# A change to a kernel

A Trainium2 kernel in raw Bass. Each change is traced through the code before it is run; then its result is given, and at the end why.

## The inputs

From the reference program:

~~~python
kernel_name = 'mk_seq_preln_d2_jaxref_r8_25b8b1'
~~~

The reference program's inputs, by name, type and shape:

~~~text
L0_attn_x: float32 [8, 512, 128]
L0_attn_Wq: float32 [128, 128]
L0_attn_bq: float32 [128]
L0_attn_Wk: float32 [128, 128]
L0_attn_bk: float32 [128]
L0_attn_Wv: float32 [128, 128]
L0_attn_bv: float32 [128]
L0_attn_W1: float32 [128, 128]
L0_attn_b1: float32 [128]
L0_attn_W2: float32 [512, 128]
L0_attn_b2: float32 [512]
L0_attn_W3: float32 [128, 512]
L0_attn_b3: float32 [128]
L0_ffn_W_r: float32 [128, 128]
L0_ffn_W_k: float32 [128, 128]
L0_ffn_W_v: float32 [128, 128]
L0_ffn_mu_r: float32 [128]
L0_ffn_mu_k: float32 [128]
L1_attn_ln1_g: float32 [128]
L1_attn_ln1_b: float32 [128]
L1_attn_wq: float32 [128, 128]
L1_attn_wk: float32 [128, 128]
L1_attn_wv: float32 [128, 128]
L1_attn_wo: float32 [128, 128]
L1_attn_ln2_g: float32 [128]
L1_attn_ln2_b: float32 [128]
L1_attn_cms_w1: float32 [3, 128, 512]
L1_attn_cms_b1: float32 [3, 512]
L1_attn_cms_w2: float32 [3, 512, 128]
L1_attn_cms_b2: float32 [3, 128]
L1_ffn_integration_weight: float32 [128]
L1_ffn_mu: float32 [128]
L1_ffn_router_w1: float32 [128, 32]
L1_ffn_router_b1: float32 [32]
L1_ffn_router_w2: float32 [32, 8]
L1_ffn_router_b2: float32 [8]
L1_ffn_halt_w1: float32 [128, 32]
L1_ffn_halt_b1: float32 [32]
L1_ffn_halt_w2: float32 [32, 1]
L1_ffn_halt_b2: float32 [1]
L1_ffn_expert_w1: float32 [8, 256, 64]
L1_ffn_expert_b1: float32 [8, 64]
L1_ffn_expert_w2: float32 [8, 64, 384]
L1_ffn_expert_b2: float32 [8, 384]
L1_ffn_shared_w1: float32 [256, 64]
L1_ffn_shared_b1: float32 [64]
L1_ffn_shared_w2: float32 [64, 384]
L1_ffn_shared_b2: float32 [384]
L1_ffn_shared_weight: float32 []
L1_ffn_refine_w1: float32 [128, 256]
L1_ffn_refine_b1: float32 [256]
L1_ffn_refine_w2: float32 [256, 128]
L1_ffn_refine_b2: float32 [128]
~~~

## The kernel

This version passes the check below. Parts that the changes do not touch are left out, as marked.

~~~python
import numpy as np
import concourse.bass as bass
from concourse import mybir
from contextlib import ExitStack
F32 = mybir.dt.float32
F32R = mybir.dt.float32r
BF16 = mybir.dt.bfloat16
U32 = mybir.dt.uint32
I32 = mybir.dt.int32
ALU = mybir.AluOpType
ACT = mybir.ActivationFunctionType
AXX = mybir.AxisListType.X
P = 128
SEQ = 512
NSEQ = 8
TILES = SEQ // P
NT = NSEQ * TILES
HEADS, HD = 16, 8
LEVELS = 3
HC = 4
EXPERTS = 8
EHID = 64
HHID = 32
LN_EPS = 1e-5
# ... lines 25 to 38 left out
PASSES = ((0, 0), (1, 0), (0, 1))
def columns(table):
    at, out = 0, {}
# ... lines 42 to 56 left out
k_sw p_set z_fill
r_xn r_y r_xa r_tr r_xT r_h r_g r_l r_v r_th r_one
so_oh so_pf so_v so_pos
sc0 sc1 g_in0 g_in1 g_in2 g_in3 y_out0 y_out1
xs0 xs1 xs2 xs3 wa0 wa1 wa2 wa3 w_second
p_t p_h p_q a_x a_g a_t a_l v_b v_ab v_c v_el v_up
# ... lines 63 to 68 stand in the diff
Z_FILLS = 16
GROUPS = []
for _h, _it in PHASES:
    GROUPS += [("S", _h, _it, _i) for _i in range(HSEQ)] + [("E", _h, _it, _i) for _i in range(TILES_H // TILES)]
# ... lines 73 to 82 left out
EXP_G = [g for g in range(NG) if GROUPS[g][0] == "E"]
# ... lines 84 to 86 left out
AHEAD = 3
# ... lines 88 to 93 left out
for _t in range(-AHEAD, NSEQ + 1):
    if _t >= 1:
# ... lines 96 to 102 stand in the diff
    end = [("T", s + 3)] if s + 3 < NG and turned_in(s + 3) and s + 3 not in held else []
    if s + 1 in LATE_STARTS:
# ... lines 105 to 111 left out
def need(eng, sem, value):
    if not isinstance(value, int) or value > 0:
        eng.wait_ge(sem, value)
def settle(eng, S):
    eng.wait_ge(S["x_in0"], 16)
def pairs(eng, body):
    body(0)
    with eng.Fori(1, NSEQ // 2) as pair:
        body(pair * 2)
# ... lines 121 to 131 left out
def build(nc, x, early, late, experts, seconds, out):
    with ExitStack() as ctx:
        S = {n: ctx.enter_context(nc.semaphore(n)) for n in SEMAPHORES}
        def sb(name, shape, dt=F32):
            return ctx.enter_context(nc.sbuf_tensor(name, shape, dt))
        PS = ctx.enter_context(nc.psum_tensor("PS", [P, 8, 512], F32))
        X = sb("X", [P, NT, P])
        MV = sb("MV", [P, 2, NT, 2])
        RS = sb("RS", [P, 2, NT])
        SD = sb("SD", [P, NT])
        small = sb("small", [P, 512])
        WL = sb("WL", [P, LATE_N])
        KEEP_N, TEMP_N = 20350, 22200
        with nc.sbuf_tensor("KEEP_R", [P, KEEP_N], F32R) as KEEP_R, nc.sbuf_tensor("TEMP_R", [P, TEMP_N], F32R) as TEMP_R:
            pass
        KEEP = sb("KEEP", [P, KEEP_N])
        TEMP = sb("TEMP", [P, TEMP_N])
        LX = sb("LX", [P, 6 * SEQ + P + 2 * TILES_H])
        def cut(region, at):
            pos = [at]
            def take(*shape):
                n = int(np.prod(shape))
                ap = region[:, pos[0]:pos[0] + n]
                pos[0] += n
                assert pos[0] <= region.shape[1], (pos[0], region.shape)
                if len(shape) == 2:
                    ap = ap.rearrange("p (a b) -> p a b", a=shape[0])
                elif len(shape) == 4:
                    ap = ap.rearrange("p (a b c d) -> p a b c d", a=shape[0], b=shape[1], c=shape[2])
                elif len(shape) == 3:
                    ap = ap.rearrange("p (a b c) -> p a b c", a=shape[0], b=shape[1])
                return ap
            return take
        WE = TEMP[:, 0:EARLY_N]
        def we(name):
            a, z = EARLY_AT[name]
            return WE[:, a:z]
        def wl(name):
            a, z = LATE_AT[name]
            return WL[:, a:z]
# ... lines 172 to 175 left out
        v1 = sm(NT)
# ... lines 177 to 186 left out
        def tiles(ap, t):
            return ap[:, bass.ds(t * TILES, TILES)]
        def bc(ap, n=P):
            return ap.unsqueeze(2).to_broadcast([P, ap.shape[1], n])
        def rows(ap, n=TILES):
            return ap.unsqueeze(1).to_broadcast([P, n, ap.shape[1]])
# ... lines 193 to 199 left out
        on = ta(2, TILES, P)
# ... lines 201 to 222 left out
        d_G = kc3(2, HC * SEQ)
        kdr = cut(TEMP_R, EARLY_N)
        hTr = kdr(2, 2, SEQ)
        Gr = kdr(2, 2, HC * SEQ)
        CW_AT, CW_N = EARLY_AT["cw1"][0], LEVELS * 512 + (LEVELS - 1) * 512
        CWr = kdr(2, CW_N)
        kd = cut(KEEP, 0)
        Y1, YV2 = kd(NT, P), kd(NT, 2 * P)
        HS = kd(NSEQ, SEQ)
        G = KEEP[:, 3 * NT * P:3 * NT * P + 4 * SEQ].rearrange("p (s k d) -> p s k d", s=4, k=2)
        xTs = kd(2, 2, SEQ)
        hT = kd(3, SEQ)
        tx = cut(TEMP, 0)
        XS = tx(8, TILES, 2 * P)
        W1 = tx(4, TILES, 1 + 2 * EHID)
        EW2 = tx(EXPERTS * 384)
        TG = tx(4, TILES, 257)
        BC = tx(4, TILES, P)
        AB = [tx(2, SEQ), LX[:, 0:2 * SEQ].rearrange("p (a b) -> p a b", a=2)]
# ... lines 242 to 259 stand in the diff
        AS = so(NT)
        te = so(2, TILES_H).bitcast(I32)
        te2 = LX[:, 6 * SEQ + P:6 * SEQ + P + 2 * TILES_H].rearrange("p (a b) -> p a b", a=2).bitcast(I32)
        ixf = so(NT, 2)
        swc, hosw, nhosw, asw = so(1), so(1), so(1), so(1)
        rf = TEMP[:, 8192 + 16 * (1 + 2 * EHID):8192 + 16 * (1 + 2 * EHID) + 4 * SEQ].rearrange("p (a b) -> p a b", a=2)
        ot = TEMP[:, 8192 + 16 * (1 + 2 * EHID) + EXPERTS * 384:8192 + 16 * (1 + 2 * EHID) + EXPERTS * 384 + 2 * SEQ]\
            .rearrange("p (a j d) -> p a j d", a=2, j=TILES)
        X1d = [nc.dram_tensor(f"slots1_{h}", (TILES_H * P, P), F32, kind="Internal").ap() for h in (0, 1)]
        X2d = [nc.dram_tensor(f"slots2_{h}", (TILES_H * P, 2 * P), F32, kind="Internal").ap() for h in (0, 1)]
        Y1d = [nc.dram_tensor(f"moved1_{h}", (TILES_H * P, 2 * P), F32, kind="Internal").ap() for h in (0, 1)]
        Y2d = [nc.dram_tensor(f"moved2_{h}", (TILES_H * P, P), F32, kind="Internal").ap() for h in (0, 1)]
        SC = [S["sc0"], S["sc1"]]
# ... lines 273 to 278 left out
        def q_part(g, u, a, z):
            bank = q_bank(g, u)
# ... lines 281 to 297 left out
        def _(sp):
            for t in range(NSEQ // 2):
                sp.dma_start(X[:, 2 * t * TILES:2 * (t + 1) * TILES, :], x_in[t]).then_inc(S[f"x_in{t}"], 16)
            sp.dma_start(WE[:, FIRST_N:], early[:, FIRST_N:]).then_inc(S["w_early"], 16)
            sp.dma_start(WL[:, :], late).then_inc(S["w_late"], 16)
            sp.wait_ge(S["p_set"], 1)
            for d in (*X1d, *X2d):
                flat = d.rearrange("(p a) d -> p (a d)", p=P)
# ... lines 306 to 312 stand in the diff
                return nc.values_load_multi_w_load_instructions(row, engines=[mybir.EngineType.SP], min_val=0, max_val=(EXPERTS - 1) * P,
                                                                skip_runtime_bounds_check_because="clamped to the last expert")[1]
            def load_in(g):
# ... lines 316 to 322 stand in the diff
                if e >= 8:
                    sp.wait_ge(S["v_el"], EXP_G[e - 8] + 1)
                src = slot_rows((X1d if it == 1 else X2d)[h], i)
                sp.dma_start(XS[:, e % 8, :, 0:it * P], src).then_inc(XSL[e % 4], 16)
# ... lines 327 to 335 left out
            def store(g):
# ... lines 337 to 339 left out
                dst = slot_rows((Y1d if it == 1 else Y2d)[h], i)
# ... lines 341 to 358 left out
        def _(pool):
# ... lines 360 to 375 left out
            pool.tensor_copy(W2r[:, 0], we("w2")).then_inc(S["w_split"], 1)
            pool.wait_ge(S["w_split"], 1)
            pool.tensor_tensor(W2r[:, 1], we("w2"), W2r[:, 0].bitcast(F32), ALU.subtract).then_inc(S["w_split"], 1)
# ... lines 379 to 434 left out
            pool.tensor_copy(CWr[:, 0], flat).then_inc(S["w_split"], 1)
# ... lines 436 to 446 stand in the diff
                    pool.tensor_tensor(hTr[:, k, 1], d_hT[:, k], hTr[:, k, 0].bitcast(F32), ALU.subtract).then_inc(S["c3_h"], 1)
                for k in (0, 1):
                    t = b + k
                    pool.tensor_tensor(tiles(X, t), tiles(X, t), tiles(XP, t), ALU.add).then_inc(S["c3_xa"], 1)
# ... lines 451 to 478 stand in the diff
                w = (3 - it) * P
                src = (Y1d if it == 1 else Y2d)[h]
                need(pool, S["v_up"], 2 * (n - 3))
                for k in (0, 1):
# ... lines 483 to 498 stand in the diff
                pool.tensor_tensor(tiles(X, t), tiles(X, t), rows(fbiw), ALU.add).then_inc(S["d_xb"], 1)
            for ph, (h, it) in enumerate(PHASES):
                done = [g for g in EXP_G if g <= last_group(ph)]
                for a in (0, 1):
                    pool.wait_ge(YOUT[a], 16 * sum(g % 2 == a for g in done))
                for m in range(HT + 4):
# ... lines 505 to 510 left out
        def _(dve):
            def all_stats(t, k, src, n, done, total=None):
                total = done + t + 1 if total is None else total
                read, done_tiles = S[f"st_a{done // NSEQ}"], S["st_b"]
                for j in range(TILES):
                    last = dve.bn_stats(stat[:, k, j], src[:, bass.ds(t * TILES + j, 1), :].rearrange("p a d -> p (a d)"))
                last.then_inc(read, 1)
                settle(dve, S)
                dve.wait_ge(read, t + 1)
                for j in range(TILES):
                    last = dve.bn_aggr(mvt[:, k, j], stat[:, k, j])
                last.then_inc(done_tiles, 1)
                dve.wait_ge(done_tiles, total)
                dve.tensor_copy(tiles(MV[:, n], t), mvt[:, k]).then_inc(S["st_c"], 1)
            def finish_ln(n, count, done):
                dve.wait_ge(S["st_c"], done)
                dve.tensor_scalar(v1, MV[:, n, :, 1], LN_EPS, None, ALU.add).then_inc(S["ln_var"], 1)
# ... lines 528 to 530 left out
            half = NT // 2
# ... lines 532 to 626 left out
                dve.tensor_scalar(low, ratio[:, 1], LN_EPS, None, ALU.add).then_inc(S["ln_var"], 1)
# ... lines 628 to 698 left out
            dve.wait_ge(S["st_c"], 4 * NSEQ)
            dve.tensor_scalar(v1, MV[:, 1, :, 1], LN_EPS, None, ALU.add).then_inc(S["ln_var"], 1)
            dve.wait_ge(S["ln_sd"], 10)
            dve.reciprocal(RS[:, 1, :], SD[:, :]).then_inc(S["ln_rs"], 1)
            dve.wait_ge(S["k_sw"], 1)
# ... lines 704 to 771 stand in the diff
                dve.tensor_reduce(nte, cmpa, AXX, ALU.add).then_inc(S["so_v"], 1)
                dve.wait_ge(S["so_v"], z + 3)
                dve.tensor_tensor(cuma, rows(nte, 8), wl("upto").rearrange("p (a b) -> p a b", a=8), ALU.mult).then_inc(S["so_v"], 1)
                dve.wait_ge(S["so_v"], z + 4)
                dve.tensor_reduce(cumI, cuma, AXX, ALU.add).then_inc(S["so_v"], 1)
                dve.wait_ge(S["so_v"], z + 5)
# ... lines 778 to 784 stand in the diff
                dve.wait_ge(S["so_v"], z + 8)
                dve.tensor_tensor(picked, rank, hot, ALU.mult).then_inc(S["so_v"], 1)
                dve.wait_ge(S["so_v"], z + 9)
                dve.tensor_scalar(te2[:, h], tef, float(EXPERTS - 1), 384.0, ALU.min, ALU.mult)
                dve.tensor_scalar(te[:, h], tef, float(EXPERTS - 1), float(P), ALU.min, ALU.mult).then_inc(S["so_v"], 1)
                dve.wait_ge(S["so_v"], z + 10)
                dve.tensor_reduce(posf, picked, AXX, ALU.add).then_inc(S["so_v"], 1)
                dve.wait_ge(S["so_v"], z + 12)
                dve.tensor_copy(posu, posf).then_inc(S["so_v"], 1)
                dve.wait_ge(S["so_v"], z + 13)
                dve.tensor_scalar(pos_a, posu, 127, 2, ALU.bitwise_and, ALU.logical_shift_left)
                dve.tensor_scalar(pos_b, posu, 7, 3, ALU.logical_shift_right, ALU.bitwise_and)
                dve.tensor_scalar(pos_c, posu, 9, 9, ALU.logical_shift_right, ALU.logical_shift_left).then_inc(S["so_v"], 1)
                dve.wait_ge(S["so_v"], z + 14)
                dve.tensor_tensor(pos_a, pos_a, pos_b, ALU.bitwise_or).then_inc(S["so_v"], 1)
                dve.wait_ge(S["so_v"], z + 15)
# ... lines 801 to 819 stand in the diff
            dve.wait_ge(S["r_th"], 1)
# ... lines 821 to 828 stand in the diff
            def abs_b(g):
# ... lines 830 to 832 left out
            def elements(g):
# ... lines 834 to 840 left out
                if kind == "E":
# ... lines 842 to 847 stand in the diff
                dve.wait_ge(S["a_l"], 2 * (g // 2) + 2)
                dve.wait_ge(S["a_t"], UNIT_AT[g + 1])
                if kind == "S":
                    z = TG[:, g % 4, :, 0]
                    part = slice(TILES * t, TILES * (t + 1))
# ... lines 853 to 886 left out
            def update(ph, m):
                h, it = PHASES[ph]
                n, at = 16 * ph + m, HT * h + m
                w = (3 - it) * P
                dst = YV2[:, at] if it == 1 else Y1[:, at]
# ... lines 892 to 923 left out
        def _(act):
            def root(count):
                act.wait_ge(S["ln_var"], count)
                act.activation(SD[:, :], v1, ACT.Sqrt).then_inc(S["ln_sd"], 1)
# ... lines 928 to 1053 left out
                    turned(t - 1, 1 - k)
            turned(NSEQ - 1, 1)
# ... lines 1056 to 1062 stand in the diff
                    need(act, S["c3_h"], t - 1)
                    need(act, S["c3_w1"], 12 * b - 4 + 4 * k)
# ... lines 1065 to 1096 stand in the diff
                act.wait_ge(S["v_ab"], 2 * b + 2)
                act.activation(AB[b % 2], AB[b % 2], ACT.Exp).then_inc(S["a_l"], 1)
                act.wait_ge(S["a_l"], 2 * b + 1)
                act.activation(AB[b % 2], AB[b % 2], ACT.Ln, bias=1.0).then_inc(S["a_l"], 1)
# ... lines 1101 to 1109 left out
            def hidden_gelu(g):
# ... lines 1111 to 1113 left out
                bank = 2 + x % 2
# ... lines 1115 to 1124 left out
            def turned(g):
                kind, h, it, i = GROUPS[g]
                x = HID_AT[g]
                for part in range(it):
                    act.wait_ge(S["p_t"], PART_AT[g] + part + 1)
                    need(act, S["p_h"], x - 1)
                    if part == 0:
                        bank = x % 2 if it == 1 else 0
# ... lines 1133 to 1169 left out
        def _(pe):
# ... lines 1171 to 1174 left out
            def turn_tiles(bank, src, eye):
                for j in range(TILES):
                    last = pe.transpose(PS[:, bank, P * j:P * (j + 1)], src[:, j], eye)
                return last
# ... lines 1179 to 1391 left out
                    b_values(s)
# ... lines 1393 to 1470 stand in the diff
                return nc.values_load_multi_w_load_instructions(row, engines=[mybir.EngineType.PE], min_val=0, max_val=(EXPERTS - 1) * 384,
                                                                skip_runtime_bounds_check_because="clamped to the last expert")[1]
            def g_control(g, u, at):
                kind, h, it, i = GROUPS[g]
# ... lines 1475 to 1481 stand in the diff
                if kind == "S":
                    if it == 1:
                        pe.wait_ge(S["r_one"], h + 1)
# ... lines 1485 to 1490 left out
                else:
                    pe.wait_ge(S["a_g"], HID_AT[g] + 1)
                    if u == 0:
                        pe.wait_ge(S["w_second"], 16)
                        pe.wait_ge(S["so_v"], SORT_N * h + 11)
                        at = seconds_of(h, i)
# ... lines 1497 to 1504 left out
            def g_hidden(g):
                kind, h, it, i = GROUPS[g]
                x, e = HID_AT[g], EXP_AT[g]
                bank = 2 + x % 2
# ... lines 1509 to 1512 left out
                if kind == "E":
                    pe.wait_ge(WA[e % 4], 64 * (e // 4 + 1))
                    for j in range(TILES):
                        part = slice(P * j, P * (j + 1))
# ... lines 1517 to 1523 left out
            def g_turn(g):
# ... lines 1525 to 1529 left out
                if kind == "E":
                    pe.wait_ge(XSL[e % 4], 16 * (e // 4 + 1))
                    src = XS[:, e % 8]
# ... lines 1533 to 1658 left out
    for n, part in enumerate((1, 2, 0)):
        at, of = slice(P * n, P * (n + 1)), slice(P * part, P * (part + 1))
# ... lines 1661 to 1676 left out
~~~

## The check

Each version is built for the chip and then run in the instruction-level simulator with its race detector on. The run must end, and the outputs must be finite and agree with the reference within bounds. A version can fail by a data race, a semaphore race, a deadlock, NaN or inf, wrong values, a read of memory that it has not written, or a refusal by the build. The simulator fills memory that was never written with NaN and refuses most reads of bytes that still belong to an earlier tile. The race detector takes semaphore waits and drains, with what follows from them, as order. Queue order serves between TensorE's matmuls and transposes, except in the row-tile case below; on another engine it does not order a compute instruction's write after an earlier compute instruction's read, whatever the distance. It also counts as data races, when nothing orders them, two engines on one PSUM bank and 32-partition quadrant, reads included; two matmuls from different row tiles of one tiling mode into one bank and quadrant; and two Pool instructions in which different Q7 cores both read or both write the same 16 partitions, the cores being counted from each operand's start partition. A wait on an engine's compute instruction covers its earlier compute instructions. Most reads of SBUF or PSUM bytes last written under another tensor's name are refused, padding included.

## Change 1, to the kernel above

~~~diff
--- before.py
+++ after.py
@@ -63,6 +63,8 @@
 f_t f_x f_1 f_g f_2 e_t e_x d_xb
 """.split()
 HSEQ = NSEQ // 2
+RANK_BANK = (0, 7)
+ROUTED_0, ROUTED = 5, 5 + 5 * (NSEQ // 2)
 HT = NT // 2
 TILES_H = 40
 PHASES = ((0, 1), (1, 1), (0, 2), (1, 2))
@@ -96,7 +98,7 @@
         STATS_C[_t - 1] = 2 * NSEQ + len(STATS_B) + len(STATS_C) + 1
     if with_b(_t) is not None:
         STATS_B[with_b(_t)] = 2 * NSEQ + len(STATS_B) + len(STATS_C) + 1
-LATE_STARTS = (4, 32, 46)
+LATE_STARTS = (32, 46)
 def turn_steps(s):
     held = {g for f in LATE_STARTS for g in (f, f + 1, f + 2)}
     middle = [("H", s + 2)] if s + 2 < NG and turned_in(s + 2) and not ({s + 2} & (held - {f + 2 for f in LATE_STARTS})) else []
@@ -242,18 +244,22 @@
         UV = LX[:, 2 * SEQ:6 * SEQ].rearrange("p (a j d) -> p a j d", a=2, j=TILES)
         zeros = LX[:, 2 * SEQ:6 * SEQ]
         fbiw = LX[:, 6 * SEQ:6 * SEQ + P]
-        xnb = TEMP[:, 0:NSEQ * SEQ].rearrange("p (a j d) -> p a j d", a=NSEQ, j=TILES)
-        tr_ = cut(TEMP, 8192 + 16 * (1 + 2 * EHID) + EXPERTS * 384 + 16 * 257)
+        xnb_0 = LX[:, 2 * SEQ:6 * SEQ].rearrange("p (a j d) -> p a j d", a=HSEQ, j=TILES)
+        xnb_1 = TEMP[:, 8 * SEQ:12 * SEQ].rearrange("p (a j d) -> p a j d", a=HSEQ, j=TILES)
+        xnb = [xnb_0[:, n] for n in range(HSEQ)] + [xnb_1[:, n] for n in range(HSEQ)]
+        tr_ = cut(KEEP[:, 0:3 * NT * P], 11 * 1024)
         triB, onesB = tr_(64).bitcast(BF16), tr_(64).bitcast(BF16)
         oh = tr_(2, 132).bitcast(BF16).rearrange("p h (i e) -> p h i e", e=EXPERTS)
-        lg, m8 = tr_(2, TILES, 8), tr_(2, TILES, 8)
-        ix = tr_(2, TILES * 8).bitcast(U32)
+        lg, m8 = tr_(NT // 2, 8), tr_(NT // 2, 8)
+        ix = tr_(NT // 2 * 8).bitcast(U32)
         dd, th = tr_(NT), tr_(NT)
         cnt, nte, cumI, offu = tr_(8), tr_(8), tr_(8), tr_(8)
+        tr_ = cut(LX[:, 0:2 * SEQ], 0)
         cmpa, cuma = tr_(8, 16), tr_(8, 8)
         rank, picked = tr_(2 * HT, 8), tr_(2 * HT, 8)
         posf = tr_(2 * HT)
         posu, pos_a, pos_b, pos_c = [tr_(2 * HT).bitcast(U32) for _ in range(4)]
+        tr_ = cut(KEEP, 39 * SEQ)
         cmpt, tef = tr_(TILES_H, 8), tr_(TILES_H)
         pos = so(2, 2 * HT).bitcast(U32)
         cK, AK = so(2, NT), so(2, NT)
@@ -306,7 +312,7 @@
                 for a in range(0, flat.shape[1], 4 * SEQ):
                     n = min(4 * SEQ, flat.shape[1] - a)
                     sp.dma_start(flat[:, a:a + n], zeros[:, 0:n]).then_inc(S["z_fill"], 16)
-            sp.wait_ge(S["ln_rs"], 12)
+            sp.wait_ge(S["ln_rs"], 13)
             sp.dma_start(EW2, seconds).then_inc(S["w_second"], 16)
             def experts_of(h, i):
                 row = te[0:1, h, TILES * i:TILES * (i + 1)]
@@ -316,7 +322,9 @@
                 _, h, it, i = GROUPS[g]
                 e = EXP_AT[g]
                 sp.wait_ge(SC[h], 16 * 2 * HT * it)
-                if e == 0:
+                if e == 4:
+                    sp.wait_ge(S["r_y"], NSEQ)
+                    sp.wait_ge(S["r_xa"], NSEQ)
                     sp.wait_ge(S["r_tr"], NSEQ)
                 if e >= 4:
                     sp.wait_ge(S["p_t"], PART_AT[EXP_G[e - 4] + 1])
@@ -436,11 +444,34 @@
             pool.wait_ge(S["w_split"], 3)
             pool.tensor_tensor(CWr[:, 1], flat, CWr[:, 0].bitcast(F32), ALU.subtract).then_inc(S["w_split"], 1)
             pool.wait_ge(S["ln_rs"], 11)
+            def moved(half):
+                for t in range(HSEQ * half, HSEQ * (half + 1)):
+                    pool.wait_ge(S["r_xn"], t + 1)
+                    pool.tensor_tensor(tiles(Y1, t), xnb[t], rows(wl("murow")), ALU.subtract).then_inc(S["r_y"], 1)
+                for t in range(HSEQ * half, HSEQ * (half + 1)):
+                    pool.tensor_tensor(tiles(X, t), tiles(X, t), xnb[t], ALU.add).then_inc(S["r_xa"], 1)
+                pool.wait_ge(S["r_y"], HSEQ * (half + 1))
+                pool.wait_ge(S["r_xa"], HSEQ * (half + 1))
+            def scatter(ph, m):
+                h, it = PHASES[ph]
+                n = HT * h + m
+                src = Y1[:, n] if it == 1 else YV2[:, n]
+                dst = (X1d if it == 1 else X2d)[h]
+                for k in (0, 1):
+                    pool.indirect_dma_start(dst, bass.IndirectOffsetOnAxis(ap=pos[:, h, 2 * m + k:2 * m + k + 1], axis=0),
+                                            src, None).then_inc(SC[h], 16)
+            def ones_row(h):
+                pool.wait_ge(S["c3_xb"], NSEQ)
+                pool.wait_ge(S["r_l"], HSEQ * (h + 1))
+                pool.memset(HS[96:97, HSEQ * h:HSEQ * (h + 1)], 1.0).then_inc(S["r_one"], 1)
+                pool.wait_ge(S["so_pos"], h + 1)
             def c3(b):
                 for k in (0, 1):
                     t = b + k
                     need(pool, S["c3_tr"], t - 1)
                     normed(t, k, XP, 1, d_xc, d_xn, S["c3_xc"], S["c3_xn"])
+                if b == NSEQ - 2:
+                    moved(0)
                 for k in (0, 1):
                     t = b + k
                     pool.wait_ge(S["c3_hT"], t + 1)
@@ -451,28 +482,24 @@
                     settle(pool, S)
                     pool.wait_ge(S["c3_xa"], t + 1)
                     pool.tensor_tensor(tiles(X, t), tiles(X, t), rows(we("cb2row")), ALU.add).then_inc(S["c3_xb"], 1)
-            pairs(pool, c3)
             pool.wait_ge(S["w_late"], 16)
             pool.tensor_tensor(fbiw, wl("fb2row"), wl("iwrow"), ALU.mult).then_inc(S["p_set"], 1)
-            for t in range(NSEQ):
-                pool.wait_ge(S["r_xn"], t + 1)
-                pool.tensor_tensor(tiles(Y1, t), xnb[:, t], rows(wl("murow")), ALU.subtract).then_inc(S["r_y"], 1)
-            for t in range(NSEQ):
-                pool.tensor_tensor(tiles(X, t), tiles(X, t), xnb[:, t], ALU.add).then_inc(S["r_xa"], 1)
-            pool.wait_ge(S["r_y"], NSEQ)
-            pool.wait_ge(S["r_xa"], NSEQ)
+            pool.wait_ge(S["z_fill"], 16 * Z_FILLS)
+            pool.wait_ge(S["p_set"], 2)
             pool.memset(hT[EHID:P], 0.0).then_inc(S["p_set"], 1)
             pool.wait_ge(S["p_set"], 3)
             pool.memset(hT[EHID:EHID + 1], 1.0).then_inc(S["p_set"], 1)
             pool.wait_ge(S["p_set"], 4)
-            def scatter(ph, m):
-                h, it = PHASES[ph]
-                n = HT * h + m
-                src = Y1[:, n] if it == 1 else YV2[:, n]
-                dst = (X1d if it == 1 else X2d)[h]
-                for k in (0, 1):
-                    pool.indirect_dma_start(dst, bass.IndirectOffsetOnAxis(ap=pos[:, h, 2 * m + k:2 * m + k + 1], axis=0),
-                                            src, None).then_inc(SC[h], 16)
+            for b in range(0, NSEQ, 2):
+                c3(b)
+            ones_row(0)
+            for m in range(HT):
+                scatter(0, m)
+            moved(1)
+            ones_row(1)
+            for m in range(HT):
+                need(pool, S["v_el"], 3 * m // 4 - 1)
+                scatter(1, m)
             def gather(ph, m):
                 h, it = PHASES[ph]
                 n = 16 * ph + m
@@ -483,16 +510,6 @@
                     pool.indirect_dma_start(G[:, n % 4, k, 0:w], None, src,
                                             bass.IndirectOffsetOnAxis(ap=pos[:, h, 2 * m + k:2 * m + k + 1], axis=0))\
                         .then_inc(GIN[n % 4], 16)
-            pool.wait_ge(S["z_fill"], 16 * Z_FILLS)
-            for h in (0, 1):
-                pool.wait_ge(S["r_l"], HSEQ * (h + 1))
-                ones = HS[96:97, HSEQ * h:HSEQ * (h + 1)]
-                pool.memset(ones, 1.0).then_inc(S["r_one"], 1)
-                pool.wait_ge(S["so_pos"], h + 1)
-                for m in range(HT):
-                    if h == 1:
-                        pool.wait_ge(S["v_el"], 1 + 3 * m // 4)
-                    scatter(h, m)
             pool.wait_ge(S["r_one"], 2)
             for t in range(NSEQ):
                 pool.wait_ge(S["r_xa"], t + 1)
@@ -704,68 +721,62 @@
             dve.tensor_scalar(hosw, swc, 0.00625, -0.00625, ALU.mult, ALU.add)
             dve.tensor_scalar(nhosw, swc, -0.00625, 0.00625, ALU.mult, ALU.add)
             dve.tensor_scalar(asw, swc, -0.0125, -0.0125, ALU.mult, ALU.add).then_inc(S["b_om"], 1)
-            def c3(b):
-                for lev in range(LEVELS):
-                    if lev < LEVELS - 1:
-                        for k in (0, 1):
-                            for c in range(HC):
-                                dve.wait_ge(S["c3_g"], 12 * b + 8 * lev + 4 * k + c + 1)
-                                dve.tensor_tensor(Gr[:, k, 1, SEQ * c:SEQ * (c + 1)], d_G[:, k, SEQ * c:SEQ * (c + 1)],
-                                                  Gr[:, k, 0, SEQ * c:SEQ * (c + 1)].bitcast(F32), ALU.subtract)\
-                                    .then_inc(S["c3_lo"], 1)
-                    for k in (0, 1):
-                        t = b + k
-                        dve.wait_ge(S["c3_w2"], 3 * b + 2 * lev + k + 1)
-                        if lev < LEVELS - 1:
-                            dve.tensor_scalar(hTr[:, k, 0], PS[:, 6 + k, :], we("cb2")[:, lev:lev + 1], None, ALU.add)\
-                                .then_inc(S["c3_uhi"], 1)
-                            dve.wait_ge(S["c3_uhi"], 2 * b + 2 * lev + k + 1)
-                            dve.scalar_tensor_tensor(hTr[:, k, 1], PS[:, 6 + k, :], we("cb2")[:, lev:lev + 1],
-                                                     hTr[:, k, 0].bitcast(F32), ALU.add, ALU.subtract).then_inc(S["c3_w2e"], 1)
-                        else:
-                            dve.wait_ge(S["c3_xb"], t + 1)
-                            dve.tensor_tensor(tiles(X, t), PS[:, 6 + k, :].rearrange("p (j d) -> p j d", j=TILES),
-                                              tiles(X, t), ALU.add).then_inc(S["c3_w2e"], 1)
-                            settle(dve, S)
-                            dve.wait_ge(S["c3_w2e"], 3 * b + 2 * lev + k + 1)
-                            all_stats(t, k, X, 0, 4 * NSEQ)
-            pairs(dve, c3)
-            dve.wait_ge(S["st_c"], 5 * NSEQ)
-            dve.tensor_scalar(v1, MV[:, 0, :, 1], LN_EPS, None, ALU.add).then_inc(S["ln_var"], 1)
-            dve.wait_ge(S["ln_sd"], 11)
-            dve.reciprocal(RS[:, 0, :], SD[:, :]).then_inc(S["ln_rs"], 1)
+            def half_variance(h):
+                part = slice(HT * h, HT * (h + 1))
+                dve.wait_ge(S["st_c"], 4 * NSEQ + HSEQ * (h + 1))
+                dve.tensor_scalar(v1[:, part], MV[:, 0, part, 1], LN_EPS, None, ALU.add).then_inc(S["ln_var"], 1)
+            def half_scale(h):
+                part = slice(HT * h, HT * (h + 1))
+                dve.wait_ge(S["ln_sd"], 11 + h)
+                dve.reciprocal(RS[:, 0, part], SD[:, part]).then_inc(S["ln_rs"], 1)
             def r_norm(t):
-                dve.wait_ge(S["ln_rs"], 12)
+                dve.wait_ge(S["ln_rs"], 12 + t // HSEQ)
                 for j in range(TILES):
                     n = TILES * t + j
-                    last = dve.tensor_scalar(xnb[:, t, j], X[:, n], MV[:, 0, n, 0:1], RS[:, 0, n:n + 1],
+                    last = dve.tensor_scalar(xnb[t][:, j], X[:, n], MV[:, 0, n, 0:1], RS[:, 0, n:n + 1],
                                              ALU.subtract, ALU.mult)
                 last.then_inc(S["r_xn"], 1)
+            def routes_0():
+                dve.wait_ge(S["r_l"], HSEQ)
+                dve.tensor_tensor(lg, PS[:, 5, 0:HT * 8].rearrange("p (j e) -> p j e", j=HT), rows(wl("rb2")[:, 0:8], HT), ALU.add)\
+                    .then_inc(S["r_v"], 1)
+                dve.wait_ge(S["r_v"], 1)
+                for j in range(HT):
+                    last = dve.max(m8[:, j], lg[:, j])
+                last.then_inc(S["r_v"], 1)
+                dve.wait_ge(S["r_v"], 2)
+                for j in range(HT):
+                    last = dve.max_index(ix[:, 8 * j:8 * j + 8], m8[:, j], lg[:, j])
+                last.then_inc(S["r_v"], 1)
+                dve.tensor_tensor(dd[:, 0:HT], m8[:, :, 0], m8[:, :, 1], ALU.subtract).then_inc(S["r_v"], 1)
+                dve.wait_ge(S["r_v"], 3)
+                dve.tensor_copy(ixf[:, 0:HT], ix.rearrange("p (j e) -> p j e", j=HT)[:, :, 0:2]).then_inc(S["r_v"], 1)
             def r_route(t):
-                k = t % 2
+                at = ROUTED_0 + 5 * (t - HSEQ)
+                part = slice(TILES * (t % 2), TILES * (t % 2 + 1))
                 dve.wait_ge(S["r_l"], t + 1)
-                dve.tensor_tensor(lg[:, k], PS[:, 4 + k, 0:32].rearrange("p (j e) -> p j e", j=TILES), rows(wl("rb2")), ALU.add)\
+                dve.tensor_tensor(lg[:, part], PS[:, 4 + t % 2, 0:32].rearrange("p (j e) -> p j e", j=TILES), rows(wl("rb2")), ALU.add)\
                     .then_inc(S["r_v"], 1)
-                dve.wait_ge(S["r_v"], 5 * t + 1)
-                for j in range(TILES):
-                    last = dve.max(m8[:, k, j], lg[:, k, j])
+                dve.wait_ge(S["r_v"], at + 1)
+                for j in range(part.start, part.stop):
+                    last = dve.max(m8[:, j], lg[:, j])
                 last.then_inc(S["r_v"], 1)
-                dve.wait_ge(S["r_v"], 5 * t + 2)
-                for j in range(TILES):
-                    last = dve.max_index(ix[:, k, 8 * j:8 * j + 8], m8[:, k, j], lg[:, k, j])
+                dve.wait_ge(S["r_v"], at + 2)
+                for j in range(part.start, part.stop):
+                    last = dve.max_index(ix[:, 8 * j:8 * j + 8], m8[:, j], lg[:, j])
                 last.then_inc(S["r_v"], 1)
-                dve.tensor_tensor(tiles(dd, t), m8[:, k, :, 0], m8[:, k, :, 1], ALU.subtract).then_inc(S["r_v"], 1)
-                dve.wait_ge(S["r_v"], 5 * t + 3)
-                dve.tensor_copy(tiles(ixf, t), ix[:, k].rearrange("p (j e) -> p j e", j=TILES)[:, :, 0:2]).then_inc(S["r_v"], 1)
+                dve.tensor_tensor(tiles(dd, t), m8[:, part, 0], m8[:, part, 1], ALU.subtract).then_inc(S["r_v"], 1)
+                dve.wait_ge(S["r_v"], at + 3)
+                dve.tensor_copy(tiles(ixf, t), ix.rearrange("p (j e) -> p j e", e=8)[:, part, 0:2]).then_inc(S["r_v"], 1)
             def hots(h):
                 mine = ixf[:, HT * h:HT * (h + 1)].rearrange("p n k -> p (n k)")
-                dve.wait_ge(S["r_v"], 5 * HSEQ * (h + 1))
+                dve.wait_ge(S["r_v"], ROUTED if h else ROUTED_0)
                 dve.tensor_tensor(oh[:, h, 0:2 * HT], rows(wl("iota"), 2 * HT), bc(mine, EXPERTS), ALU.is_equal).then_inc(S["so_oh"], 1)
             def sort(h):
-                hot = oh[:, h, 0:2 * HT]
+                hot, bank = oh[:, h, 0:2 * HT], RANK_BANK[h]
                 dve.wait_ge(S["so_pf"], h + 1)
                 z = SORT_N * h
-                dve.tensor_copy(cnt, PS[:, 6 + h, 16 * HT:16 * HT + 8]).then_inc(S["so_v"], 1)
+                dve.tensor_copy(cnt, PS[:, bank, 16 * HT:16 * HT + 8]).then_inc(S["so_v"], 1)
                 dve.wait_ge(S["so_v"], z + 1)
                 dve.tensor_tensor(cmpa, bc(cnt, 16), rows(wl("thr"), 8), ALU.is_gt).then_inc(S["so_v"], 1)
                 dve.wait_ge(S["so_v"], z + 2)
@@ -778,7 +789,7 @@
                 dve.tensor_tensor(offu, cumI, nte, ALU.subtract).then_inc(S["so_v"], 1)
                 dve.tensor_tensor(cmpt, bc(wl("iota40"), 8), rows(cumI, TILES_H), ALU.is_ge).then_inc(S["so_v"], 1)
                 dve.wait_ge(S["so_v"], z + 6)
-                prefix = PS[:, 6 + h, 0:16 * HT].rearrange("p (i e) -> p i e", e=EXPERTS)
+                prefix = PS[:, bank, 0:16 * HT].rearrange("p (i e) -> p i e", e=EXPERTS)
                 dve.scalar_tensor_tensor(rank, rows(offu, 2 * HT), float(P), prefix, ALU.mult, ALU.add).then_inc(S["so_v"], 1)
                 dve.wait_ge(S["so_v"], z + 7)
                 dve.tensor_reduce(tef, cmpt, AXX, ALU.add).then_inc(S["so_v"], 1)
@@ -801,19 +812,60 @@
                 dve.tensor_tensor(pos[:, h], pos_a, pos_c, ALU.bitwise_or).then_inc(S["so_v"], 1)
                 dve.wait_ge(S["so_v"], z + SORT_N)
                 dve.memset(stat[:, 0, 0, 0:1], 0.0).then_inc(S["so_pos"], 1)
-            for t in (0, 1, 2):
-                r_norm(t)
+            def c3_low(b, lev, k):
+                for c in range(HC):
+                    dve.wait_ge(S["c3_g"], 12 * b + 8 * lev + 4 * k + c + 1)
+                    dve.tensor_tensor(Gr[:, k, 1, SEQ * c:SEQ * (c + 1)], d_G[:, k, SEQ * c:SEQ * (c + 1)],
+                                      Gr[:, k, 0, SEQ * c:SEQ * (c + 1)].bitcast(F32), ALU.subtract).then_inc(S["c3_lo"], 1)
+            def c3_next(b, lev, k):
+                dve.wait_ge(S["c3_w2"], 3 * b + 2 * lev + k + 1)
+                dve.tensor_scalar(hTr[:, k, 0], PS[:, 6 + k, :], we("cb2")[:, lev:lev + 1], None, ALU.add).then_inc(S["c3_uhi"], 1)
+                dve.wait_ge(S["c3_uhi"], 2 * b + 2 * lev + k + 1)
+                dve.scalar_tensor_tensor(hTr[:, k, 1], PS[:, 6 + k, :], we("cb2")[:, lev:lev + 1],
+                                         hTr[:, k, 0].bitcast(F32), ALU.add, ALU.subtract).then_inc(S["c3_w2e"], 1)
+            def c3_out(b, k):
+                t, done = b + k, 3 * b + 2 * (LEVELS - 1) + k + 1
+                dve.wait_ge(S["c3_w2"], done)
+                dve.wait_ge(S["c3_xb"], t + 1)
+                dve.tensor_tensor(tiles(X, t), PS[:, 6 + k, :].rearrange("p (j d) -> p j d", j=TILES), tiles(X, t),
+                                  ALU.add).then_inc(S["c3_w2e"], 1)
+                settle(dve, S)
+                dve.wait_ge(S["c3_w2e"], done)
+                all_stats(t, k, X, 0, 4 * NSEQ)
+            dve.wait_ge(S["z_fill"], 16 * Z_FILLS)
             dve.tensor_copy(triB, wl("before"))
             dve.memset(onesB, 1.0)
             dve.memset(oh[:, :, 2 * HT:], 0.0)
-            for t in range(NSEQ):
+            for b in range(0, NSEQ, 2):
+                routing, sorting = b == HSEQ, b == NSEQ - 2
+                if sorting:
+                    routes_0()
+                    hots(0)
+                for lev in range(LEVELS - 1):
+                    c3_low(b, lev, 0)
+                    if routing and lev == 0:
+                        half_scale(0)
+                    c3_low(b, lev, 1)
+                    if routing:
+                        r_norm(2 * lev)
+                    c3_next(b, lev, 0)
+                    c3_next(b, lev, 1)
+                    if routing:
+                        r_norm(2 * lev + 1)
+                    if sorting and lev == 0:
+                        sort(0)
+                c3_out(b, 0)
+                c3_out(b, 1)
+                if b == HSEQ - 2:
+                    half_variance(0)
+            half_variance(1)
+            half_scale(1)
+            for t in range(HSEQ, HSEQ + 3):
+                r_norm(t)
+            for t in range(HSEQ, NSEQ):
                 if t + 3 < NSEQ:
                     r_norm(t + 3)
                 r_route(t)
-                if t == HSEQ - 1:
-                    hots(0)
-                if t == HSEQ:
-                    sort(0)
             hots(1)
             sort(1)
             dve.wait_ge(S["b_om"], 33)
@@ -821,8 +873,8 @@
             dve.tensor_scalar(cK[:, 0], th, 1.0, hosw, ALU.add, ALU.mult)
             dve.tensor_scalar(cK[:, 1], th, -1.0, nhosw, ALU.add, ALU.mult).then_inc(S["b_om"], 1)
             dve.wait_ge(S["b_om"], 34)
-            dve.wait_ge(S["r_y"], NSEQ)
-            dve.wait_ge(S["z_fill"], 16 * Z_FILLS)
+            dve.wait_ge(S["r_y"], HSEQ)
+            dve.wait_ge(S["r_xa"], HSEQ)
             def copy_b(g, u):
                 dve.wait_ge(S["p_q"], UNIT_AT[g] + u + 1)
                 dve.tensor_copy(BC[:, g % 4, q_tiles(g, u)], q_part(g, u, 0, P)).then_inc(S["v_b"], 1)
@@ -842,6 +894,7 @@
                     y, w = XS[:, e % 8, :, 0:P], XS[:, e % 8, :, P:2 * P]
                 elif it == 1:
                     y = tiles(Y1, t)
+                    dve.wait_ge(S["r_y"], t + 1)
                 else:
                     y, w = tiles(YV2, t)[:, :, 0:P], tiles(YV2, t)[:, :, P:2 * P]
                 n = CHAIN_AT[g] + (kind == "S")
@@ -1056,7 +1109,7 @@
             root(10)
             act.wait_ge(S["w_late"], 16)
             act.activation(swc, wl("shw"), ACT.Tanh, scale=0.5).then_inc(S["k_sw"], 1)
-            def c3(b):
+            def c3_turned(b):
                 for k in (0, 1):
                     t = b + k
                     act.wait_ge(S["c3_tr"], t + 1)
@@ -1065,32 +1118,48 @@
                     act.activation(hTr[:, k, 0], PS[:, k, :], ACT.Identity, scale=we("ln2_g"), bias=we("ln2_b"))
                     act.activation(d_hT[:, k], PS[:, k, :], ACT.Identity, scale=we("ln2_g"), bias=we("ln2_b"))\
                         .then_inc(S["c3_hT"], 1)
+            def c3_gelu(b, lev, k):
+                need(act, S["c3_w2"], 3 * b + 2 * lev + k - 1)
+                for c in range(HC):
+                    act.wait_ge(S["c3_w1"], 12 * b + 8 * lev + 4 * k + c + 1)
+                    bias = we("cb1")[:, 4 * lev + c:4 * lev + c + 1]
+                    if lev < LEVELS - 1:
+                        act.activation(Gr[:, k, 0, SEQ * c:SEQ * (c + 1)], PS[:, 2 + c, :], ACT.Gelu_apprx_tanh, bias=bias)
+                    act.activation(d_G[:, k, SEQ * c:SEQ * (c + 1)], PS[:, 2 + c, :], ACT.Gelu_apprx_tanh, bias=bias)\
+                        .then_inc(S["c3_g"], 1)
+            def half_root(h):
+                part = slice(HT * h, HT * (h + 1))
+                act.wait_ge(S["ln_var"], 11 + h)
+                act.activation(SD[:, part], v1[:, part], ACT.Sqrt).then_inc(S["ln_sd"], 1)
+            def r_evacuate(t, part):
+                act.wait_ge(S["r_tr"], t + 1)
+                if part == 0:
+                    need(act, S["r_h"], t - 1)
+                act.activation(xTs[:, t % 2, part], PS[:, t % 2, :], ACT.Copy).then_inc(S["r_xT"], 1)
+            def r_gelu(t):
+                act.wait_ge(S["r_h"], t + 1)
+                act.activation(HS[:, t], PS[:, t if t < HSEQ else 2 + t % 2, :], ACT.Gelu, bias=wl("gb")).then_inc(S["r_g"], 1)
+            for b in range(0, NSEQ, 2):
+                c3_turned(b)
+                if b == HSEQ:
+                    half_root(0)
                 for lev in range(LEVELS):
                     for k in (0, 1):
-                        need(act, S["c3_w2"], 3 * b + 2 * lev + k - 1)
-                        for c in range(HC):
-                            act.wait_ge(S["c3_w1"], 12 * b + 8 * lev + 4 * k + c + 1)
-                            bias = we("cb1")[:, 4 * lev + c:4 * lev + c + 1]
-                            if lev < LEVELS - 1:
-                                act.activation(Gr[:, k, 0, SEQ * c:SEQ * (c + 1)], PS[:, 2 + c, :], ACT.Gelu_apprx_tanh, bias=bias)
-                            act.activation(d_G[:, k, SEQ * c:SEQ * (c + 1)], PS[:, 2 + c, :], ACT.Gelu_apprx_tanh, bias=bias)\
-                                .then_inc(S["c3_g"], 1)
-            pairs(act, c3)
-            root(11)
-            def r_evacuate(t):
-                act.wait_ge(S["r_tr"], t + 1)
-                need(act, S["r_h"], t - 1)
-                act.activation(xTs[:, t % 2, 0], PS[:, t % 2, :], ACT.Copy).then_inc(S["r_xT"], 1)
-            def r_gelu(t):
-                act.wait_ge(S["r_h"], t + 1)
-                act.activation(HS[:, t], PS[:, 2 + t % 2, :], ACT.Gelu, bias=wl("gb")).then_inc(S["r_g"], 1)
+                        if b == HSEQ and lev == LEVELS - 1:
+                            r_evacuate(2 * k, k)
+                            r_evacuate(2 * k + 1, k)
+                        c3_gelu(b, lev, k)
+                if b == HSEQ:
+                    for t in range(HSEQ):
+                        r_gelu(t)
+            half_root(1)
             act.preload_act_table_set("gelu_and_others")
-            for t in range(NSEQ + 1):
+            for t in range(HSEQ, NSEQ + 1):
                 if t < NSEQ:
-                    r_evacuate(t)
-                if t >= 1:
+                    r_evacuate(t, 0)
+                if t >= HSEQ + 1:
                     r_gelu(t - 1)
-            act.wait_ge(S["r_v"], 5 * NSEQ - 1)
+            act.wait_ge(S["r_v"], ROUTED - 1)
             act.activation(th, dd, ACT.Tanh, scale=0.5).then_inc(S["r_th"], 1)
             def soft(b):
                 act.preload_act_table_set("natural_log_exp_and_others")
@@ -1393,78 +1462,112 @@
             finish(NSEQ - 1, 1, NSEQ)
             pe.wait_ge(S["ln_rs"], 11)
             pe.wait_ge(S["w_split"], 4)
-            def c3(b):
+            pe.wait_ge(S["w_late"], 16)
+            eye = wl("lident")
+            def c3_turn(b):
                 for k in (0, 1):
                     t = b + k
                     pe.wait_ge(S["c3_xn"], t + 1)
                     need(pe, S["c3_hT"], t - 1)
+                    if b == NSEQ - 2:
+                        pe.wait_ge(S["r_g"], k + 1)
                     turn(k, d_xn, k, ident).then_inc(S["c3_tr"], 1)
-                for lev in range(LEVELS):
-                    for k in (0, 1):
-                        if lev == 0:
-                            pe.wait_ge(S["c3_h"], b + k + 1)
-                        else:
-                            pe.wait_ge(S["c3_w2e"], 3 * b + 2 * (lev - 1) + k + 1)
+            def c3_first(b, lev, k):
+                if lev == 0:
+                    pe.wait_ge(S["c3_h"], b + k + 1)
+                else:
+                    pe.wait_ge(S["c3_w2e"], 3 * b + 2 * (lev - 1) + k + 1)
+                for c in range(HC):
+                    need(pe, S["c3_g"], 12 * b + 8 * lev + 4 * k + c - 3)
+                    if b == NSEQ - 2 and lev + k == 0:
+                        if c < 2:
+                            pe.wait_ge(S["r_g"], c + 3)
+                        if c == 3:
+                            pe.wait_ge(S["r_v"], 1)
+                    at = 512 * lev + P * c
+                    for n, (pw, px) in enumerate(PASSES):
+                        last = pe.matmul(PS[:, 2 + c, :], CWr[:, pw, at:at + P], hTr[:, k, px], start=n == 0, stop=n == 2)
+                    last.then_inc(S["c3_w1"], 1)
+            def c3_second(b, lev, k):
+                pe.wait_ge(S["c3_g"], 12 * b + 8 * lev + 4 * k + 4)
+                need(pe, S["c3_w2e"], 3 * b + 2 * lev + k - 1)
+                w2 = we("cw2")[:, 512 * lev:512 * (lev + 1)]
+                if lev < LEVELS - 1:
+                    for c in range(HC):
+                        pe.wait_ge(S["c3_lo"], 8 * b + 8 * lev + 4 * k + c + 1)
+                        at = LEVELS * 512 + 512 * lev + P * c
+                        for n, (pw, px) in enumerate(PASSES):
+                            last = pe.matmul(PS[:, 6 + k, :], CWr[:, pw, at:at + P], Gr[:, k, px, SEQ * c:SEQ * (c + 1)],
+                                             start=c + n == 0, stop=c == HC - 1 and n == 2)
+                else:
+                    for j in range(TILES):
                         for c in range(HC):
-                            need(pe, S["c3_g"], 12 * b + 8 * lev + 4 * k + c - 3)
-                            at = 512 * lev + P * c
-                            for n, (pw, px) in enumerate(PASSES):
-                                last = pe.matmul(PS[:, 2 + c, :], CWr[:, pw, at:at + P], hTr[:, k, px],
-                                                 start=n == 0, stop=n == 2)
-                            last.then_inc(S["c3_w1"], 1)
-                    for k in (0, 1):
-                        pe.wait_ge(S["c3_g"], 12 * b + 8 * lev + 4 * k + 4)
-                        need(pe, S["c3_w2e"], 3 * b + 2 * lev + k - 1)
-                        w2 = we("cw2")[:, 512 * lev:512 * (lev + 1)]
-                        if lev < LEVELS - 1:
-                            for c in range(HC):
-                                pe.wait_ge(S["c3_lo"], 8 * b + 8 * lev + 4 * k + c + 1)
-                                at = LEVELS * 512 + 512 * lev + P * c
-                                for n, (pw, px) in enumerate(PASSES):
-                                    last = pe.matmul(PS[:, 6 + k, :], CWr[:, pw, at:at + P], Gr[:, k, px, SEQ * c:SEQ * (c + 1)],
-                                                     start=c + n == 0, stop=c == HC - 1 and n == 2)
-                        else:
-                            for j in range(TILES):
-                                for c in range(HC):
-                                    last = pe.matmul(PS[:, 6 + k, P * j:P * (j + 1)],
-                                                     d_G[:, k, SEQ * c + P * j:SEQ * c + P * (j + 1)],
-                                                     w2[:, P * c:P * (c + 1)], start=c == 0, stop=c == HC - 1)
-                        last.then_inc(S["c3_w2"], 1)
-            pairs(pe, c3)
-            pe.wait_ge(S["ln_rs"], 12)
-            pe.wait_ge(S["w_late"], 16)
-            eye = wl("lident")
+                            last = pe.matmul(PS[:, 6 + k, P * j:P * (j + 1)],
+                                             d_G[:, k, SEQ * c + P * j:SEQ * c + P * (j + 1)],
+                                             w2[:, P * c:P * (c + 1)], start=c == 0, stop=c == HC - 1)
+                last.then_inc(S["c3_w2"], 1)
             def r_turn(t):
                 pe.wait_ge(S["r_xn"], t + 1)
                 need(pe, S["r_xT"], t - 1)
-                turn_tiles(t % 2, xnb[:, t], eye).then_inc(S["r_tr"], 1)
+                turn_tiles(t % 2, xnb[t], eye).then_inc(S["r_tr"], 1)
             def r_hidden(t):
-                pe.wait_ge(S["r_xT"], t + 1)
-                need(pe, S["r_g"], t - 1)
-                pe.matmul(PS[:, 2 + t % 2, :], wl("gA"), xTs[:, t % 2, 0], start=True, stop=True).then_inc(S["r_h"], 1)
+                first = t < HSEQ
+                pe.wait_ge(S["r_xT"], max(t + 1, t + 3 if t < 2 else 0) if first else t + 1)
+                if first:
+                    if t >= 2:
+                        pe.wait_ge(S["c3_g"], 12 * HSEQ + 8 * (LEVELS - 1) + 4 + t - 1)
+                else:
+                    need(pe, S["r_g"], t - 1)
+                pe.matmul(PS[:, t if first else 2 + t % 2, :], wl("gA"), xTs[:, t % 2, t // 2 if first else 0],
+                          start=True, stop=True).then_inc(S["r_h"], 1)
             def r_logits(t):
                 pe.wait_ge(S["r_g"], t + 1)
-                need(pe, S["r_v"], 5 * (t - 2) + 1)
+                bank, at = (5, 32 * t) if t < HSEQ else (4 + t % 2, 0)
+                if t >= HSEQ + 2:
+                    pe.wait_ge(S["r_v"], ROUTED_0 + 5 * (t - 2 - HSEQ) + 1)
                 for j in range(TILES):
-                    last = pe.matmul(PS[:, 4 + t % 2, 8 * j:8 * j + 8], HS[:, t, P * j:P * (j + 1)], wl("rw2"), start=True, stop=True)
+                    last = pe.matmul(PS[:, bank, at + 8 * j:at + 8 * j + 8], HS[:, t, P * j:P * (j + 1)], wl("rw2"),
+                                     start=True, stop=True)
                 last.then_inc(S["r_l"], 1)
             def r_ranks(h):
                 pe.wait_ge(S["so_oh"], h + 1)
-                width = (2 * HT + 1) * EXPERTS
-                pe.matmul(PS[:, 6 + h, 0:width], triB, oh[:, h].rearrange("p i e -> p (i e)"), start=True, stop=False)
+                width, bank = (2 * HT + 1) * EXPERTS, RANK_BANK[h]
+                pe.matmul(PS[:, bank, 0:width], triB, oh[:, h].rearrange("p i e -> p (i e)"), start=True, stop=False)
                 for i in range(2 * HT):
-                    last = pe.matmul(PS[:, 6 + h, EXPERTS * (i + 1):width].rearrange("p (i e) -> p i e", e=EXPERTS), onesB,
+                    last = pe.matmul(PS[:, bank, EXPERTS * (i + 1):width].rearrange("p (i e) -> p i e", e=EXPERTS), onesB,
                                      oh[:, h, i:i + 1].to_broadcast([P, 2 * HT - i, EXPERTS]), start=False, stop=i == 2 * HT - 1)
                 last.then_inc(S["so_pf"], 1)
-            for t in range(NSEQ + 2):
+            for b in range(0, NSEQ, 2):
+                routing, sorting = b == HSEQ, b == NSEQ - 2
+                c3_turn(b)
+                if sorting:
+                    for t in range(HSEQ):
+                        r_logits(t)
+                for lev in range(LEVELS):
+                    c3_first(b, lev, 0)
+                    if routing and lev == 2:
+                        r_turn(2)
+                        r_turn(3)
+                    c3_first(b, lev, 1)
+                    if sorting and lev == 0:
+                        r_ranks(0)
+                    c3_second(b, lev, 0)
+                    if routing and lev == 2:
+                        for t in range(HSEQ):
+                            r_hidden(t)
+                    c3_second(b, lev, 1)
+                    if routing and lev == 1:
+                        r_turn(0)
+                        r_turn(1)
+            pe.wait_ge(S["ln_rs"], 13)
+            pe.wait_ge(S["so_pos"], 1)
+            for t in range(HSEQ, NSEQ + 2):
                 if t < NSEQ:
                     r_turn(t)
-                if 1 <= t <= NSEQ:
+                if HSEQ + 1 <= t <= NSEQ:
                     r_hidden(t - 1)
-                if t >= 2:
+                if t >= HSEQ + 2:
                     r_logits(t - 2)
-                if t == HSEQ + 2:
-                    r_ranks(0)
             r_ranks(1)
             def seconds_of(h, i):
                 row = te2[0:1, h, TILES * i:TILES * (i + 1)]
@@ -1475,7 +1578,7 @@
                 q, e = UNIT_AT[g] + u, EXP_AT[g]
                 bank = q_bank(g, u)
                 if q == 0:
-                    pe.wait_ge(S["r_v"], 5 * NSEQ)
+                    pe.wait_ge(S["r_v"], ROUTED)
                 if q == 1:
                     pe.wait_ge(S["so_pos"], 2)
                 need(pe, S["a_t"], q - 1)
~~~

### Trace

**1. Hunks in order.**
- Adds `RANK_BANK = (0, 7)`, `ROUTED_0 = 5`, `ROUTED = 25`; `LATE_STARTS` loses 4.
- Layout: `xnb_0` in LX[1024:3072] (over `zeros`, `UV`); `xnb_1` in TEMP[4096:6144]; `triB`…`offu` in KEEP from 11264; `cmpa`…`pos_c` in LX[0:1024]; `cmpt`, `tef` in KEEP from 19968.
- SP: `ln_rs` 13; the `r_y`, `r_xa`, `r_tr` waits stand at `e == 4`.
- Pool: `moved`, `ones_row`, unrolled `c3`, `hT` memsets ahead of it, new `v_el` pacing.
- DVE: c3 split; half-0 norm, route and sort inside pairs b=4 and 6.
- ACT: `half_root`, `r_evacuate(t, part)`, `r_gelu` reading bank t.
- PE: half-0 turns, hidden, logits and ranks interleaved on banks 0-3, 5, 0.

**2. Sizes.** KEEP from 11264: 64+64+264+128+128+128+32+32+32 = 872, ending at 12136 of 12288. `oh` is 264 bf16 per half = 33×8. LX: 128+64+256+256+32+128 = 864 of 1024. KEEP 19968+320+40 = 20328 of 20350. `xTs` spans 16384..18432 and `hT` 18432..19968, so `cmpt` begins right after `hT`. No tensor grows.

**3. Counts.** `ln_var`/`ln_sd`: 10 before, halves give 11 and 12. `ln_rs`: 11, then 12 and 13, matching `12 + t // HSEQ`. `routes_0` increments `r_v` five times; `r_route(4..7)` adds 20, total 25. ACT's wait at 24 is the last `dd` write. `half_variance(0)` waits `st_c` 36 = 32+4 after b=2. `p_set`: fbiw makes 2, the memsets 3 and 4.

**4. Cycle in b=4?** PE lev 1 ends with `r_turn(0)`, `r_turn(1)` needing `r_xn` 1, 2, produced in DVE lev 0. At lev 2 `r_turn(2)` needs `r_xn` 3 (DVE lev 1, after `c3_low(4,1,1)`) and `r_xT` 1; `r_turn(3)` needs `r_xn` 4, after `c3_next(4,1,1)`, whose `c3_w2` came earlier on PE. ACT runs `r_evacuate(0,0)`, `(1,0)`, gelu k=0, `(2,1)`, `(3,1)`, gelu k=1. `c3_first(4,2,1)` follows turns 2 and 3 and needs only gelu k=0. `r_evacuate(2,1)` has part 1 and skips the `r_h` wait. The chain advances.

**5. Banks in b=4.** `r_turn(0)` writes bank 0 after `c3_first(4,0,0)` waited `c3_h`, which Pool raises after `c3_hT`. `r_hidden(0)` waits `r_xT` 3, the evacuation of t=2 from bank 0; t=1 waits 4 for bank 1. For t=2: 48+16+4+1 = 69 = the count of gelu (4,2,1,c=0), reading bank 2; t=3 waits 70 for bank 3. The `xTs` slots are (0,0), (1,0), (0,1), (1,1), matching `t // 2`. Both sides agree.

**6. Banks in b=6.** `c3_turn` waits `r_g` k+1 before banks 0, 1. `r_logits(0..3)` fill bank 5 columns 0..128; bank 5's last reader, gelu (4,2,1,c=3), precedes `r_gelu` on ACT, and `r_g` covers it. `c3_first(6,0,0)` waits `r_g` 3, 4 for banks 2, 3 and `r_v` 1 for bank 5. `r_ranks(0)` writes bank 0 after `c3_h` 7. DVE `hots(0)` precedes `c3_low(6,0,0)`, and of Pool's work at b=6 `r_l` 4 needs only `c3_xn` 7, 8, issued by Pool before `moved(0)`. `r_turn(4)` reuses bank 0 behind `so_pos` 1. No overlap remains.

**7. `rows(wl("rb2")[:, 0:8], HT)`.** Passing code uses `rows(wl("rb2"))` against a [4,8] operand, so the row is 8 wide and the slice is the whole of it.

**8. Read-modify-write of X.** `moved(0)` adds into X tiles 0..3 after `r_xn`, which follows DVE's `c3_out` of those tiles in a chain of waits (`c3_w2e`, `st_c`, `ln_rs`). `r_y` t+1 covers the DVE reads for the `r_xa` adds, since those waits come earlier on the Pool queue. `moved(1)` is ordered the same way through `ln_rs` 13.

**9. `zeros` against `xnb_0` and `UV`.** DVE waits `z_fill` 256 before the loop. `UV` writes follow `r_y` 4 and `r_xa` 4 on DVE; PE's transposes of `xnb_0` are covered through `r_l` 4. Closed by those waits.

**10. `xnb_1` against c3's TEMP buffers and XS.** `r_norm(4)` waits `ln_rs` 13, after `c3_out(6,1)`, so all c3 matmuls are done. XS slot e spans 1024 columns: slots 0..3 are TEMP[0:4096], slot 4 starts at 4096, where the three waits now stand. Can `load_in` e=0 overwrite WE during c3? SP waited `ln_rs` 13 earlier on its queue. PE reads `ident` in `c3_turn(6)` and ACT reads `cb1`, both upstream of that count. Pool's `cb2row` read is covered by `c3_xb` 8 in `c3_out`.

**11. `hT` memsets and KEEP overlays.** `hT[64:128]` in KEEP[18432:19968] is now set before c3. `d_G = kc3(2, HC * SEQ)` is printed, but where `kc3` starts, and the cuts of `d_hT`, `XP`, `d_xn`, are in lines left out. Whether they reach `xTs`, `hT`, Y1 tiles 0..15 (KEEP[0:2048]), HS rows 0..3 (12288..14336) or 11264..12136 cannot be read. `ones_row` waits `c3_xb` 8 and `moved(0)` is placed after both `normed` calls of b=6. The memset also follows only `ln_rs` 11 for earlier phases. The two memsets are separated by `p_set` 3.

**12. Scratch in YV2.** KEEP 11264.. is YV2 tile 28 onward (4096+28×256). It is read last by sort(1) and ACT's tanh (`dd`, `th`). YV2 writes come from DVE, after `r_th` and `b_om` 34 are waited. `triB`, `onesB` are read by `r_ranks(1)`, covered by `so_pf` 2. `triB` and the `oh` pad are written on DVE without an increment, and `so_oh` 1 later on that engine covers them. Does DVE wait `w_late` before `wl("before")`? `k_sw` 1 follows ACT's `w_late` wait.

**13. Sort scratch in `AB[1]` (LX[0:1024]).** The first `AB[1]` writes come from `abs_b` on DVE after sort(1), whose last reads are waited at `z + SORT_N`. sort(1) rewriting sort(0)'s scratch follows the same wait.

**14. DVE reuse of `lg`, `m8`, `ix`.** `r_route(4)` writes `lg[0:4]`, last read by `max_index` in `routes_0`; `hots(0)` waited `r_v` 5. `r_route(6)` writes part 0: `r_route(5)` waited `at + 1` = 11, covering all of t=4's five counts, 6 to 10. t=7 likewise sees 16. `r_logits(6)` waits 5+0+1 = 6 for bank 4; t=7 waits 11. `r_logits(4)`, `(5)` follow `ln_rs` 13.

**15. Pacing.** `scatter(1, m)` at m=15 needs `v_el` 10, below the old 12; m=0, 1, 2 need none. Group 4 is no longer held. Its `load_in` needs `SC[0]` 512 from scatter(0), issued before `moved(1)`, which depends only on DVE's `r_norm`. Shared groups wait `r_y` t+1 and `r_one`; Pool reaches `moved(1)` and `ones_row(1)` without any `v_el` wait. The step schedule itself lies in lines left out. With `r_one` 2 needed by group 14 and scatter(1) needing groups 0..9 only, the printed waits show no cycle. `ones_row(1)` writes HS after `r_l` 8.

**16. `xTs` reuse.** `r_evacuate(4,0)` waits `r_h` 3, covering hidden(0) and (2); t=5 waits 4. `turned` for group 4 follows every `r_gelu` on ACT, which waited `r_h` 8.

**17. Weighing.** No printed line gives a fault on any schedule. The open points are the unseen c3 offsets in KEEP and the unseen schedule after 4 leaves `LATE_STARTS`; either would most likely show as a race. The riskiest new access is `r_hidden(2)` writing bank 2 inside c3's level 2 at b=4, closed by `pe.wait_ge(S["c3_g"], 12 * HSEQ + 8 * (LEVELS - 1) + 4 + t - 1)`. The version is expected to pass.

Verdict before the run: it passes the check (chance of passing: 57 in 100).

### Result

The version failed with a data race.

~~~text
RaceCondition: Serialization hazard (Pool instruction with Q7 core 0 writing SBUF partitions 96-111 then Pool instruction with Q7 core 6 writing SBUF partitions 96-111): the earlier instruction is Pool instruction #166 and engine Pool is only synchronized with Pool instructions through #165 when the current instruction issues; two Q7 cores both reading, or both writing, the same 16 SBUF partitions at the same time can corrupt data and hang the Pool engine (seen on trn2 hardware). Make the Pool engine wait for the earlier instruction's completion before it issues the current one.
Earlier instruction:
I-2023 :  PL Memset wait:S[r_l]>=4 out=[dt.float32@KEEP_set+1965888:[[20350, 1], [1, 2048]]] mode=Const constant=1065353216  update:S[r_one]++1
Current instruction:
I-2122 :  PL TensorTensor wait:S[r_xn]>=5 out=[dt.float32@KEEP_set+2048:[[20350, 128], [1, 512]]] in=[dt.float32@TEMP_set+4096:[[22200, 128], [1, 512]], dt.float32@WL_set+1011:[[1910, 128], [0, 4], [1, 128]]] op=AluOpType.subtract  update:S[r_y]++1
~~~

## Trying a fix

The earlier instruction is the memset in `ones_row(0)`: KEEP offset 1965888 is 96 * 20350 + 12288, the first `HS` row on partition 96. Its single partition starts the operand, so Q7 core 0 writes partitions 96-111. The current one is the subtract for t = 4 in `moved(1)`, which writes all 128 partitions at KEEP column 2048; there core 6 has 96-111. Different columns do not help. Between them Pool waits for `so_pos` 1 and `r_xn` 5, both raised by DVE, which never waited for `r_one` 1. The change placed `moved(1)` behind `ones_row(0)`; formerly only scatters and another core-0 memset followed, until `r_one` 2 was awaited. Pool must await the memset's completion. Inside `ones_row` the wait serves both halves. The `hT` memsets already have `p_set` waits.

~~~diff
--- before.py
+++ after.py
@@ -465,4 +465,5 @@
                 pool.wait_ge(S["r_l"], HSEQ * (h + 1))
                 pool.memset(HS[96:97, HSEQ * h:HSEQ * (h + 1)], 1.0).then_inc(S["r_one"], 1)
+                pool.wait_ge(S["r_one"], h + 1)
                 pool.wait_ge(S["so_pos"], h + 1)
             def c3(b):
~~~

The wait for `r_one` h + 1 orders each memset before every later Pool instruction, so cores 0 and 6 cannot overlap. It waits only for Pool's own preceding instruction, hence adds no cycle, and changes no count or space. Before the memsets, `c3_xb` 8 and, for the second half, `r_y` 8 and `r_xa` 8 already order Pool. The remaining risk is a later fault not yet reached: half-1 overlays or the group schedule in left-out lines. Chance of passing: 80 in 100.

The patched version passed the check.

The run confirms the cause: with only this wait added the check passes, though the patched version was not run on a chip. The patch cures the fault. It also holds `scatter(0, m)` until the memset completes, gives up no part of the change, and leaves Pool's later wait for `r_one` 2 already met. The wait at h = 1 was not tested alone. A wait for `r_one` 1 placed just before `moved(1)` would also order the reported pair, without holding the scatters; it was not run.

## Why change 1 failed

The deciding rule comes from the check: two Pool instructions in which different Q7 cores, counted from each operand's start partition, both read or both write the same 16 partitions need an order, even on disjoint bytes. Before the change, `pool.wait_ge(S["r_one"], 2)` stood between the memsets and any later Pool compute that uses those partitions through another core.

The message reports corruption and hangs seen on trn2. The Trainium skill's "GPSIMD Engine Reference" agrees that consecutive Pool instructions are no barrier between cores.

The trace in hindsight. Steps 11 and 15 looked only at what precedes the memset: "`ones_row` waits `c3_xb` 8" and "`ones_row(1)` writes HS after `r_l` 8". No step asked which Pool compute instruction follows it, or counted the Q7 cores from its start partition. Step 17's "No printed line gives a fault on any schedule" was therefore false.

Two smaller errors stand out. In step 8, the wait that covers DVE's reads of X is `r_xn` t+1, not `r_y`. In step 12, the scratch is not read last by sort(1) and ACT's tanh: DVE's two `cK` instructions read `th` after both, and the wait for `b_om` 34 covers those reads.

To carry over. When Pool work is reordered, compare the start partitions of the operands of Pool compute instructions that no longer have between them a wait or an explicit drain that covers the earlier one. Where different Q7 cores then both read or both write the same 16 partitions, confirm that a wait, a chain of waits or an explicit drain orders the later instruction after the earlier one has completed, even where the bytes are disjoint.
